# A change to a kernel

A Trainium2 kernel in raw Bass. Each change is traced through the code before it is run; then its result is given, and at the end why.

## The inputs

From the reference program:

~~~python
kernel_name = 'mk_xattn_seq_d1_seqx_r2_03d48e'
~~~

The reference program's inputs, by name, type and shape:

~~~text
x: float32 [4, 1024, 1024]
ctx_2048: float32 [4, 1601, 1024]
mask_Bx1xSxS2_ff0: float32 [4, 1, 1024, 1601]
L0_xattn_Wq: float32 [1024, 1024]
L0_xattn_bq: float32 [1024]
L0_xattn_Wk: float32 [1024, 256]
L0_xattn_bk: float32 [256]
L0_xattn_Wv: float32 [1024, 256]
L0_xattn_bv: float32 [256]
L0_xattn_Wo: float32 [1024, 1024]
L0_xattn_bo: float32 [1024]
L0_xattn_gamma: float32 [1024]
L0_xattn_beta: float32 [1024]
~~~

## The kernel

This version passes the check below. Parts that the changes do not touch are left out, as marked.

~~~python
from contextlib import ExitStack
import numpy as np
import concourse.bass as bass
from concourse import mybir
F32 = mybir.dt.float32
F32R = mybir.dt.float32r
ALU = mybir.AluOpType
ACT = mybir.ActivationFunctionType
P = 128
B, L, H = 4, 1024, 1024
S = 1601
NH, KVH, HD = 32, 8, 32
G = NH // KVH
KV = KVH * HD
KT = H // P
SCALE = float(HD) ** -0.5
EPS = 1e-6
XC = 512
NXC = B * L // XC
NCC = -(-B * S // XC)
LQ = 512
NLQ = B * L // LQ
NSTEP = NLQ * KVH
ST = -(-S // P)
SLAST = S - (ST - 1) * P
STACK = 3 * HD
# ... lines 27 to 37 stand in the diff
    mask_flat = mask.rearrange("b o l s -> (b o l) s")
    out_flat = out.rearrange("b l h -> (b l) h")
    q_dram = nc.dram_tensor("q_parts", [NLQ, KVH, 2, P, LQ], F32, kind="Internal").ap()
    k_dram = nc.dram_tensor("k_parts", [2, KV, B * S], F32, kind="Internal").ap()
    v_dram = nc.dram_tensor("v_rows", [B * S, KV], F32, kind="Internal").ap()
    a_dram = nc.dram_tensor("weighted", [NSTEP, P, LQ], F32, kind="Internal").ap()
    d_dram = nc.dram_tensor("denominators", [NSTEP, G, LQ], F32, kind="Internal").ap()
    r_dram = nc.dram_tensor("reciprocals", [NSTEP, G, LQ], F32, kind="Internal").ap()
    with ExitStack() as whole:
        ident = whole.enter_context(nc.sbuf_tensor("ident", [P, P], F32))
        mask_size = whole.enter_context(nc.sbuf_tensor("mask_size", [P, MT], F32))
        project(nc, x_flat, ctx_flat, mask_flat, wq, bq, wk, bk, wv, bv, q_dram, k_dram, v_dram, ident, mask_size)
        wo_early = whole.enter_context(nc.sbuf_tensor("wo_early", [P, EARLY, H], F32))
        attend(nc, mask_flat, q_dram, k_dram, v_dram, a_dram, d_dram, ident, mask_size, wo, wo_early)
        output(nc, x_flat, wo, wo_early, bo, gamma, beta, a_dram, d_dram, r_dram, out_flat)
def project(nc, x_flat, ctx_flat, mask_flat, wq, bq, wk, bk, wv, bv, q_dram, k_dram, v_dram, ident, mask_size):
    XG, KG = KT, KV // P
    CG = KG + XC // P
    BESIDE = {"x": [(t,) for t in range(KT)], "ctx": [(0, 1), (2, 3), (4,), (5,), (6,), (7,)]}
    HALF = H // 2
# ... lines 58 to 60 left out
    def sums(kind, c):
        return c * CG if kind == "ctx" else c * XG + NCC * CG
# ... lines 63 to 66 left out
    def bank(kind, par, g):
        return ((par * CG if kind == "ctx" else NCC * CG) + g) % 4
    def final(kind, c):
# ... lines 70 to 81 left out
    with ExitStack() as held:
        def sb(name, shape, dt=F32):
            return held.enter_context(nc.sbuf_tensor(name, shape, dt))
        def sem(name):
            return held.enter_context(nc.semaphore(name))
# ... lines 87 to 101 left out
        turned = [held.enter_context(nc.psum_tensor(f"turned{i}", [P, XC], F32)) for i in range(2)]
# ... lines 103 to 114 left out
        turn_done = sem("turn_done")
# ... lines 116 to 123 left out
        mask_in = [sem(f"mask_tile_in{i}") for i in range(2)]
# ... lines 125 to 130 left out
        def _(sp):
            def load(kind, c, half):
                u = chunk(kind, c)
                if not (isinstance(u, int) and u == 0):
                    sp.wait_ge(turn_done, u * KT + (half - 1) * KT // 2)
                src, first = (ctx_flat, start(c)) if kind == "ctx" else (x_flat, c * XC)
                cols = slice(half * HALF, (half + 1) * HALF)
                sp.dma_start(rows[:, :, cols], src[bass.ds(first, XC), cols].rearrange("(t p) h -> p t h", p=P)).then_inc(rows_in[half], 16)
            def load_mask(c, j):
                tile = c * MPC + j
                sp.wait_ge(mask_sized, tile + 1)
                sp.dma_start(landing[:, j % 2 * S:(j % 2 + 1) * S], mask_flat[bass.ds(tile * P, P), :]).then_inc(mask_in[j % 2], 16)
# ... lines 143 to 161 left out
        def _(pe):
            pe.sem_inc(sum_done, 1)
            pe.wait_ge(ident_done, 1)
            def turn(u, t):
# ... lines 166 to 168 left out
                for a in range(XC // P):
                    last = nc.tensor.transpose(turned[t % 2][:, a * P:(a + 1) * P], rows[:, a, t * P:(t + 1) * P], ident[:])
                last.then_inc(turn_done, 1)
            def three(acc, pairs):
                for n, (lhs, rhs) in enumerate(pairs):
                    last = nc.tensor.matmul(acc, lhs, rhs, start=(n == 0), stop=(n == len(pairs) - 1))
                last.then_inc(sum_done, 1)
            def step(kind, c, par):
                u = chunk(kind, c)
                hi, lo = t_hi[par], t_lo[par]
                for g, beside in enumerate(BESIDE[kind]):
# ... lines 180 to 184 left out
                    pe.wait_ge(sum_read, sums(kind, c) + (g + 1))
# ... lines 186 to 208 left out
        def _(act):
# ... lines 210 to 217 left out
            def split_weights_hi(pieces):
                for n in pieces:
                    act.wait_ge(w_in[n % LAND], n // LAND * 16 + 16)
                    nc.scalar.copy(w_pieces[n][1], landed(n)).then_inc(w_hi_done, 1)
            load_weights(range(LAND))
            def split_hi(u, t, par):
                act.wait_ge(turn_done, u * KT + (t + 1))
                nc.scalar.copy(t_hi[par][:, t, :], turned[t % 2][:]).then_inc(hi_done, 1)
# ... lines 226 to 255 left out
        def _(dve):
            dve.sem_inc(lo_done, 2)
            dve.sem_inc(sum_read, 4)
            dve.sem_inc(mask_sized, 2)
            def split_lo(u, t, par):
                dve.wait_ge(hi_done, u * KT + (t + 1))
                nc.vector.tensor_tensor(t_lo[par][:, t, :], turned[t % 2][:], t_hi[par][:, t, :].bitcast(F32), ALU.subtract).then_inc(lo_done, 1)
            def split_weights_lo(pieces):
                for n in pieces:
                    _, hi, lo = w_pieces[n]
# ... lines 266 to 268 left out
            def look_through(c, j):
                dve.wait_ge(mask_in[j % 2], c * (8 * MPC) + (j // 2 + 1) * 16)
                dve.sem_inc(mask_seen, 1)
                nc.vector.tensor_reduce(mask_size[:, bass.ds(c * MPC + j, 1)], landing[:, j % 2 * S:(j % 2 + 1) * S], mybir.AxisListType.X, ALU.max,
                                        apply_absolute_value=True).then_inc(mask_sized, 1)
            def step(kind, c, par):
                u, n0 = chunk(kind, c), sums(kind, c)
                for g, beside in enumerate(BESIDE[kind]):
# ... lines 277 to 291 left out
                    else:
# ... lines 293 to 295 left out
                        nc.vector.tensor_tensor(v_out[j % 2][:], acc[:, 0:KV], bv_row[:], ALU.add).then_inc(sum_read, 1)
# ... lines 297 to 307 left out
        def _(pool):
            nc.gpsimd.memset(ident[:], 0.0).then_inc(ident_zero, 1)
# ... lines 310 to 312 left out
            for i in range(2):
                pool.sem_inc(part_free[i], 1)
                pool.sem_inc(v_free[i], 1)
            def step(kind, c, par):
                p0 = parts(kind, c)
                for g in range(XG if kind == "x" else KG):
                    pool.wait_ge(part_lo, p0 + (g + 1))
                    for n, part in enumerate((o_hi, o_lo)):
                        if kind == "x":
                            dst = q_dram[bass.ds(c, 1), g, n].rearrange("a p l -> (a p) l")
                        else:
                            dst = k_dram[n, g * P:(g + 1) * P, bass.ds(start(c), XC)]
                        pool.dma_start(dst, part[g % 2][:].bitcast(F32)).then_inc(part_stored, 16)
                    pool.wait_ge(part_stored, p0 * 32 + 32 * (g + 1))
                    pool.sem_inc(part_free[g % 2], 1)
                if kind == "ctx":
                    for j in range(XC // P):
                        pool.wait_ge(sum_read, sums(kind, c) + (KG + j + 1 + 4))
                        pool.dma_start(v_dram[bass.ds(start(c) + j * P, P), :], v_out[j % 2][:]).then_inc(v_stored, 16)
                        pool.wait_ge(v_stored, c * (16 * XC // P) + 16 * (j + 1))
                        pool.sem_inc(v_free[j % 2], 1)
            all_chunks(pool, step)
def attend(nc, mask_flat, q_dram, k_dram, v_dram, a_dram, d_dram, ident, mask_size, wo, wo_early):
    QUAD = 4
# ... lines 337 to 364 stand in the diff
    with ExitStack() as held:
        def sb(name, shape, dt=F32):
            return held.enter_context(nc.sbuf_tensor(name, shape, dt))
# ... lines 368 to 392 stand in the diff
        flag_done = sem("flag_done")
        mask_in = [sem(f"mask_in{i}") for i in range(NLT)]
# ... lines 395 to 405 stand in the diff
        lo_copied = sem("shift_lo_copied")
        shift_in = [sem(f"shift_in{i}") for i in range(QB)]
# ... lines 408 to 413 stand in the diff
        denom_copied = sem("denom_copied")
        wo_in = sem("wo_early_in")
        sync_seen = sem("sync_seen")
        mixed_stored = [sem(f"mixed_stored{i}") for i in range(2)]
        denom_stored = [sem(f"denom_stored{i}") for i in range(2)]
        LOGITS0, MIX0, MAX0 = QB * ST * G, QB * ST, 2 * NROW
        block = held.enter_context(nc.Block())
        @block.sync
        def _(sp):
            sp.wait_ge(flag_done, 1)
            any_mask = sp.value_load(flag[0:1, 0:1], min_val=0, max_val=1)
            def load_step(b, lq, n):
                a, j = b * NB + lq, n % QB
                step = a * KVH + n
                sp.wait_ge(logit_done, step * (ST * G) + ST * G)
                sp.sem_inc(sync_seen, 1)
                for r, part in enumerate((0, 1, 0)):
                    src = q_dram[bass.ds(a, 1), n, part].rearrange("a (h d) l -> (a d) h l", d=HD)
                    sp.dma_start(q_sb[j][r * HD:(r + 1) * HD].bitcast(F32), src).then_inc(qk_in[j], 16)
                for r, part in enumerate((0, 0, 1)):
                    src = k_dram[part, n * HD:(n + 1) * HD, bass.ds(b * S, S)]
                    sp.dma_start(k_sb[j][r * HD:(r + 1) * HD, 0:S].bitcast(F32), src).then_inc(qk_in[j], 16)
                sp.wait_ge(mix_done, step * ST + ST)
                sp.sem_inc(sync_seen, 1)
# ... lines 438 to 450 stand in the diff
                    sp.sem_inc(sync_seen, 1)
                    for lt in range(NLT):
                        sp.dma_start(mask_exp[:, lt, :], mask_flat[bass.ds(a * LQ + lt * P, P), :]).then_inc(mask_exp_in, 16)
            def shift(step, j):
                sp.wait_ge(lo_copied, step + 1)
                sp.sem_inc(sync_seen, 1)
                for r in range(2):
                    sp.dma_start(q_sb[j][STACK + r:STACK + r + 1].bitcast(F32).rearrange("a h (t l) -> a (h t) l", l=P),
                                 parts_t[:, r, :].bitcast(F32)).then_inc(shift_in[j], 16)
            def store(step, par):
# ... lines 461 to 466 stand in the diff
            def batch(b, first=False, last=False):
                for lq in range(NB):
                    for n in range(KVH):
                        a = b * NB + lq
                        step = a * KVH + n
                        if n == 0:
                            load_mask_exp(a)
                        ahead = lq * KVH + n + 3
                        if ahead < NB * KVH:
                            load_step(b, ahead // KVH, ahead % KVH)
                        elif not last:
                            load_step(b + 1, 0, ahead % KVH)
                        if not (first and lq == 0 and n == 0):
# ... lines 480 to 501 stand in the diff
            batch(0, first=True)
            with sp.Fori(1, B - 1) as b:
# ... lines 504 to 525 stand in the diff
                    first = weights[buffer(s, POOL[0])]
# ... lines 527 to 651 stand in the diff
                steps(True)
            with pe.Else():
                steps(False)
# ... lines 655 to 694 stand in the diff
                if m == NROW + 3:
                    copy_lo(0)
            quad_steps(0, first=True)
            with dve.Fori(1, NQUAD - 1) as quad:
                quad_steps(quad)
            quad_steps(NQUAD - 1, last=True)
        @block.scalar
        def _(act):
# ... lines 703 to 723 stand in the diff
                nc.scalar.copy(mixed_sb[s % 2][:], mixed[:]).then_inc(mixed_copied, 1)
# ... lines 725 to 743 stand in the diff
                quad_steps(quad)
            quad_steps(NQUAD - 1, last=True)
            copy_mixed(NQUAD - 1, QUAD - 1)
            copy_denominators(NQUAD - 1, QUAD - 1)
def output(nc, x_flat, wo, wo_early, bo, gamma, beta, a_dram, d_dram, r_dram, out_flat):
    NT = OQ // P
    NOB = B * L // OQ
    RING = 2 * NT
    with ExitStack() as held:
        def sb(name, shape, dt=F32):
            return held.enter_context(nc.sbuf_tensor(name, shape, dt))
        def sem(name):
            return held.enter_context(nc.semaphore(name))
        wo_late = sb("wo_late", [P, KVH - EARLY, H])
        wo_hi, wo_lo = sb("wo_hi", [P, KVH, H], F32R), sb("wo_lo", [P, KVH, H], F32R)
        bo_row, gamma_row, beta_row = sb("bo_row", [P, H]), sb("gamma_row", [P, H]), sb("beta_row", [P, H])
        a_in = [sb(f"a_in{i}", [P, KVH, OQ]) for i in range(2)]
        r_in = [sb(f"r_in{i}", [P, KVH, OQ]) for i in range(2)]
        dens = [sb(f"dens{i}", [P, steps * G * LQ // P]) for i, steps in enumerate((KVH, NSTEP - KVH))]
        a_hi = [sb(f"a_hi{i}", [P, KVH, OQ], F32R) for i in range(2)]
        a_lo = [sb(f"a_lo{i}", [P, KVH, OQ], F32R) for i in range(2)]
        total = [sb(f"total{i}", [P, H]) for i in range(RING)]
# ... lines 766 to 769 left out
        acc = [held.enter_context(nc.psum_tensor(f"acc{i}", [P, 2, 512], F32)) for i in range(RING)]
        rows_in = sem("rows_const_in")
        w_in = [sem(f"wo_in{k}") for k in range(EARLY, KVH)]
# ... lines 773 to 781 left out
        total_done = sem("total_done")
# ... lines 783 to 787 left out
        final = sem("final")
# ... lines 789 to 795 left out
        def _(sp):
# ... lines 797 to 805 left out
            def load_weighted(i, j):
                cols = slice(j * OQ, (j + 1) * OQ)
                sp.dma_start(a_in[j][:], a_dram[bass.ds(i * KVH, KVH), :, cols].rearrange("k p l -> p k l")).then_inc(a_landed[j], 16)
            def load_reciprocals(i, j):
                cols = slice(j * OQ, (j + 1) * OQ)
                for h in range(G):
                    sp.dma_start(r_in[j][h * HD:(h + 1) * HD], r_dram[bass.ds(i * KVH, KVH), h, cols].partition_broadcast(HD)).then_inc(a_landed[j], 16)
# ... lines 813 to 816 left out
            def load_x(i, j, first=False):
                for t in range(NT):
                    if not first:
                        sp.wait_ge(stored[j * NT + t], i * 16)
                    sp.dma_start(total[j * NT + t][:], x_flat[rows_of(i, j, t), :]).then_inc(x_landed[j * NT + t], 16)
# ... lines 822 to 838 left out
        def _(pe):
            pe.sem_inc(proj_done, 2 * NT)
            with pe.Fori(0, NOB // 2) as i:
                for j in range(2):
                    pe.wait_ge(a_lo_done, i * 2 + (j + 1))
                    for t in range(NT):
                        pe.wait_ge(total_done, i * RING + (j * NT + t + 1))
                        cols = slice(t * P, (t + 1) * P)
                        for n in range(2):
                            out_cols = slice(n * 512, (n + 1) * 512)
                            for k in range(KVH):
                                if t == 0 and n == 0:
                                    pe.wait_ge(w_lo_done, k + 1)
                                for m, (a, w) in enumerate(((a_hi[j], wo_hi), (a_lo[j], wo_hi), (a_hi[j], wo_lo))):
                                    last = nc.tensor.matmul(acc[j * NT + t][:, n, :], a[:, k, cols], w[:, k, out_cols], start=(k == 0 and m == 0), stop=(k == KVH - 1 and m == 2))
                        last.then_inc(proj_done, 1)
        @block.scalar
        def _(act):
            def split_weights(slices):
                for k in slices:
                    if k >= EARLY:
                        act.wait_ge(w_in[k - EARLY], 16)
                    nc.scalar.copy(wo_hi[:, k, :], raw(k)).then_inc(w_hi_done, 1)
            for k in range(EARLY, KVH):
                act.dma_start(raw(k), wo[k * P:(k + 1) * P, :]).then_inc(w_in[k - EARLY], 16)
            def split_hi(i, j):
                act.wait_ge(normed_done, i * 2 + (j + 1))
                act.wait_ge(proj_done, i * RING + (j * NT + NT))
                nc.scalar.copy(a_hi[j][:], a_in[j][:]).then_inc(a_hi_done, 1)
# ... lines 868 to 883 left out
        def _(dve):
            dve.sem_inc(total_done, RING)
# ... lines 886 to 892 left out
            def normalise(i, j):
                dve.wait_ge(a_landed[j], i * (16 + 16 * G) + (16 + 16 * G))
# ... lines 895 to 898 left out
            def norm(i, j):
                for t in range(NT):
# ... lines 901 to 904 left out
                    nc.vector.tensor_tensor(total[r][:].rearrange("p (c n) -> p c n", c=2), acc[r][:], total[r][:].rearrange("p (c n) -> p c n", c=2), ALU.add).then_inc(total_done, 1)
                    dve.wait_ge(total_done, n + (RING + 1))
                    for c in range(2):
                        nc.vector.bn_stats(stats[r][:, c, :], total[r][:, c * 512:(c + 1) * 512]).then_inc(chain, 1)
# ... lines 909 to 931 left out
        def _(pool):
# ... lines 933 to 970 left out
~~~

## The check

Each version is built for the chip and then run in the instruction-level simulator with its race detector on. The run must end, and the outputs must be finite and agree with the reference within bounds. A version can fail by a data race, a semaphore race, a deadlock, NaN or inf, wrong values, a read of memory that it has not written, or a refusal by the build. The simulator fills memory that was never written with NaN and refuses most reads of bytes that still belong to an earlier tile.

## Change 1, to the kernel above

~~~diff
--- before.py
+++ after.py
@@ -27,11 +27,10 @@
 SHIFT = STACK + 2
 OQ = 256
 MT = B * L // P
-EARLY = 3
+EARLY = 1
 FMAX = 3.0e38
 FAR = 1.0e37
-SPAD = 1604
-HALVES = ((0, 400, 400), (800, 1202, 402))
+HALVES = ((0, 400, 400), (800, S - 402, 402))
 def xattn_program(nc, x, ctx_kv, mask, wq, bq, wk, bk, wv, bv, wo, bo, gamma, beta, out):
     x_flat = x.rearrange("b l h -> (b l) h")
     ctx_flat = ctx_kv.rearrange("b s h -> (b s) h")
@@ -337,28 +336,44 @@
     NQUAD = NSTEP // QUAD
     NROW = G * LQ // P
     LEAD = 6
-    LAG = 2
-    POOL = (0, 1, 3, 4, 6, 7, 8, 9, 10)
-    REST = tuple(st for st in range(ST) if st not in POOL)
+    REST = (2, 5, 8, 11)
+    POOL = tuple(st for st in range(ST) if st not in REST)
     RINGS = (4, 2)
-    SUMS_AT = 2
-    DENSE = [st == SUMS_AT or (st - LAG) % ST in REST for st in range(ST)]
-    TURN_AT = 10
-    PACE = [(1, 1, 0, 1) if DENSE[st] else (1, 0, 0, 1) if st == TURN_AT else (1, int(st == 9), 1, 0) for st in range(ST)]
-    LO_AT = sum(map(sum, PACE[:TURN_AT]))
-    assert sum(map(sum, PACE)) == 2 * NROW
-    assert DENSE[LAG] and DENSE[(ST - 1 + LAG) % ST]
-    MIXED_AT, DENOM_AT = 2, 3
+    BASES = 2
     NPOOL = len(POOL) - 1
+    ORDER = "LMSLSLLMSLSLLMSLLSLMSLLSLLSLMSLLSLMSLLSLLSLMSLLSLMSLLSLLSLMSLLSLPMLSLSLLMSLSLTLSLMLSLLSLLSLMSLSLLLS"
+    FIRST_MIX = 2
+    LO_AT = 25
+    assert [ORDER.count(k) for k in "LSMTP"] == [ST * G, 2 * NROW, ST, 1, 1]
+    BANKS = 3
+    USES = [k for k in ORDER if k in "LTP"]
+    assert len(USES) % BANKS == 0
+    TURN, SUMS = USES.index("T"), USES.index("P")
     QB = 4
     NLT = LQ // P
     NB = L // LQ
+    def exists(step, u):
+        k = USES[u]
+        return -1 <= step < NSTEP - 1 if k == "T" else step >= (k == "P")
+    def bank_before(step, u):
+        while True:
+            u -= BANKS
+            if u < 0:
+                step, u = step - 1, u + len(USES)
+            if step < -1:
+                return None
+            if exists(step, u):
+                return step, u
     def ring(st):
-        return (POOL, RINGS[0], 0) if st in POOL else (REST, RINGS[1], RINGS[0])
+        return (POOL, RINGS[0], BASES) if st in POOL else (REST[1:], RINGS[1], BASES + RINGS[0])
     def buffer(s, st):
+        if st == REST[0]:
+            return s % BASES
         tiles, size, first = ring(st)
         return first + (s * len(tiles) + tiles.index(st)) % size
     def tile_before(s, st):
+        if st == REST[0]:
+            return s - BASES, st
         tiles, size, _ = ring(st)
         n = s * len(tiles) + tiles.index(st) - size
         return n // len(tiles), tiles[n % len(tiles)]
@@ -368,25 +383,23 @@
         def sem(name):
             return held.enter_context(nc.semaphore(name))
         q_sb = [sb(f"q_sb{i}", [SHIFT, G, LQ], F32R) for i in range(QB)]
-        k_sb = [sb(f"k_sb{i}", [SHIFT, SPAD], F32R) for i in range(QB)]
+        k_sb = [sb(f"k_sb{i}", [SHIFT, S], F32R) for i in range(QB)]
         v_sb = [sb(f"v_sb{i}", [P, ST, HD]) for i in range(QB)]
-        mask_max = sb("mask_max", [P, NLT, SPAD])
+        mask_max = sb("mask_max", [P, NLT, S])
         mask_exp = sb("mask_exp", [P, NLT, S])
-        masked_row = [sb(f"masked_row{i}", [P, 2 * HALVES[i][2]]) for i in range(2)]
-        half_max = sb("half_max", [P, 2])
+        half_max = [sb(f"half_max{i}", [P, G, NLT, 2]) for i in range(2)]
         row_max = [sb(f"row_max{i}", [P, G, NLT]) for i in range(2)]
         parts_t = sb("parts_t", [NROW, 2, P], F32R)
-        weights = [sb(f"weights{i}", [P, G, LQ]) for i in range(sum(RINGS))]
+        weights = [sb(f"weights{i}", [P, G, LQ]) for i in range(BASES + sum(RINGS))]
         sum_pool = [sb(f"sum_pool{i}", [P, G, LQ]) for i in range(2)]
         ones = sb("ones", [P, HD])
         mixed_sb = [sb(f"mixed_sb{i}", [P, LQ]) for i in range(2)]
         denom_sb = [sb(f"denom_sb{i}", [P, LQ]) for i in range(2)]
-        count = sb("count", [P, 1])
+        count = half_max[0][:, 0, 0, 0:1]
         flag = sb("flag", [1, 1], mybir.dt.int32)
         score = [held.enter_context(nc.psum_tensor(f"score{i}", [P, 2, 512], F32)) for i in range(2)]
-        logit = [held.enter_context(nc.psum_tensor(f"logit{i}", [P, LQ], F32)) for i in range(2)]
+        logit = [held.enter_context(nc.psum_tensor(f"logit{i}", [P, LQ], F32)) for i in range(BANKS)]
         mixed = held.enter_context(nc.psum_tensor("mixed", [P, LQ], F32))
-        denom = held.enter_context(nc.psum_tensor("denom", [P, LQ], F32))
         const_done = sem("const_done")
         count_done = sem("count_done")
         total_done = sem("count_total")
@@ -395,11 +408,12 @@
         mask_ready = [sem(f"mask_ready{i}") for i in range(NLT)]
         mask_exp_in = sem("mask_exp_in")
         mask_exp_seen = sem("mask_exp_seen")
+        mask_max_seen = sem("mask_max_seen")
         mask_exp_ready = sem("mask_exp_ready")
         qk_in = [sem(f"qk_in{i}") for i in range(QB)]
         v_in = [sem(f"v_in{i}") for i in range(QB)]
         score_done = sem("score_done")
-        half_seen = sem("half_seen")
+        row_done = sem("row_max_done")
         max_done = sem("max_done")
         turn_done = sem("maxima_turned")
         hi_copied = sem("shift_hi_copied")
@@ -408,6 +422,9 @@
         logit_done = sem("logit_done")
         exp_done = sem("exp_done")
         pool_added = sem("pool_added")
+        pool_seen = sem("pool_seen")
+        rest_added = sem("rest_added")
+        rest_merged = sem("rest_merged")
         mix_done = sem("mix_done")
         mixed_copied = sem("mixed_copied")
         denom_done = sem("denom_done")
@@ -438,13 +455,12 @@
                 cols = slice(n * HD, (n + 1) * HD)
                 sp.dma_start(v_sb[j][:, 0:ST - 1, :], v_dram[bass.ds(b * S, (ST - 1) * P), cols].rearrange("(t p) d -> p t d", p=P)).then_inc(v_in[j], 16)
                 sp.dma_start(v_sb[j][0:SLAST, ST - 1, :], v_dram[bass.ds(b * S + (ST - 1) * P, SLAST), cols]).then_inc(v_in[j], 16)
-            def load_mask(a, lt):
-                sp.wait_ge(max_done, a * (2 * NROW * KVH) + 2 * G * (lt + 1))
-                sp.sem_inc(sync_seen, 1)
-                sp.dma_start(mask_max[:, lt, 0:S], mask_flat[bass.ds(a * LQ + lt * P, P), :]).then_inc(mask_in[lt], 16)
-            def mask_landed(a, lt):
-                sp.wait_ge(mask_in[lt], a * 16 + 16)
-                sp.sem_inc(mask_ready[lt], KVH // QUAD)
+            def load_mask_max(a):
+                with sp.If(any_mask > 0):
+                    for lt in range(NLT):
+                        sp.wait_ge(max_done, a * (2 * NROW * KVH) + 2 * G * (lt + 1))
+                        sp.sem_inc(sync_seen, 1)
+                        sp.dma_start(mask_max[:, lt, :], mask_flat[bass.ds(a * LQ + lt * P, P), :]).then_inc(mask_in[lt], 16)
             def load_mask_exp(a):
                 with sp.If(any_mask > 0):
                     sp.wait_ge(logit_done, a * (KVH * ST * G) + LOGITS0)
@@ -461,6 +477,7 @@
                 sp.wait_ge(mixed_copied, step + 1)
                 sp.sem_inc(sync_seen, 1)
                 sp.dma_start(a_dram[bass.ds(step, 1)].rearrange("a p l -> (a p) l"), mixed_sb[par][:]).then_inc(mixed_stored[par], 16)
+            def store_sums(step, par):
                 sp.wait_ge(denom_copied, step + 1)
                 sp.sem_inc(sync_seen, 1)
                 sp.dma_start(d_dram[bass.ds(step, 1)].rearrange("a h l -> (a h) l"), denom_sb[par][0:P:HD, :]).then_inc(denom_stored[par], 16)
@@ -480,22 +497,14 @@
                             store(step - 1, (n - 1) % 2)
                         final = last and lq == NB - 1
                         if n == KVH - 2 and not final:
-                            for lt in range(NLT - 1):
-                                load_mask(a + 1, lt)
-                            for lt in range(2):
-                                mask_landed(a + 1, lt)
-                            load_mask(a + 1, NLT - 1)
+                            load_mask_max(a + 1)
+                        if not (first and lq == 0 and n == 0):
+                            store_sums(step - 1, (n - 1) % 2)
                         if not (final and n == KVH - 1):
                             shift(step + 1, (n + 1) % QB)
-                        if n == KVH - 2 and not final:
-                            for lt in range(2, NLT):
-                                mask_landed(a + 1, lt)
             load_step(0, 0, 0)
-            for lt in range(NLT):
-                load_mask(0, lt)
+            load_mask_max(0)
             load_step(0, 0, 1)
-            for lt in range(NLT):
-                mask_landed(0, lt)
             load_step(0, 0, 2)
             shift(0, 0)
             sp.dma_start(wo_early[:], wo[0:EARLY * P].rearrange("(t p) n -> p t n", p=P)).then_inc(wo_in, 16)
@@ -504,22 +513,20 @@
                 batch(b)
             batch(B - 1, last=True)
             store(NSTEP - 1, 1)
+            store_sums(NSTEP - 1, 1)
             for i in range(2):
                 sp.wait_ge(mixed_stored[i], 16 + 16 * (NSTEP // 2))
                 sp.wait_ge(denom_stored[i], 16 + 16 * (NSTEP // 2))
             sp.wait_ge(wo_in, 16)
         @block.gpsimd
         def _(pool):
-            nc.gpsimd.memset(mask_max[:, :, S:SPAD], -FMAX).then_inc(const_done, 1)
-            pool.wait_ge(const_done, 1)
             nc.gpsimd.memset(ones[:], 1.0).then_inc(const_done, 1)
             for i, k in enumerate(k_sb):
-                pool.wait_ge(const_done, 2 + 2 * i)
-                nc.gpsimd.memset(k[0:STACK, S:SPAD].bitcast(F32), 0.0).then_inc(const_done, 1)
-                pool.wait_ge(const_done, 3 + 2 * i)
+                pool.wait_ge(const_done, 1 + i)
                 nc.gpsimd.memset(k[STACK:SHIFT, :].bitcast(F32), 1.0).then_inc(const_done, 1)
             def add(quad, s, n):
                 step, st = quad * QUAD + s, POOL[n + 1]
+                w = min(P, S - st * P)
                 pool.wait_ge(exp_done, quad * (QUAD * ST * G) + (s * ST + st + 1) * G)
                 if n == 0:
                     pool.wait_ge(denom_done, step + 1)
@@ -527,125 +534,172 @@
                 else:
                     pool.wait_ge(pool_added, step * NPOOL + n)
                     first = sum_pool[s % 2]
-                nc.gpsimd.tensor_tensor(sum_pool[s % 2][:], first[:], weights[buffer(s, st)][:], ALU.add).then_inc(pool_added, 1)
+                nc.gpsimd.tensor_tensor(sum_pool[s % 2][0:w], first[0:w], weights[buffer(s, st)][0:w], ALU.add).then_inc(pool_added, 1)
+            def add_rest(quad, s, k):
+                step, st = quad * QUAD + s, REST[k]
+                pool.wait_ge(exp_done, quad * (QUAD * ST * G) + (s * ST + st + 1) * G)
+                if k == 1:
+                    pool.wait_ge(mix_done, quad * (QUAD * ST) + (s * ST + REST[0] + 1 + MIX0))
+                else:
+                    pool.wait_ge(rest_added, step * (16 * (len(REST) - 1)) + 16 * (k - 1))
+                pool.sem_inc(pool_seen, 1)
+                pool.dma_start(weights[buffer(s, REST[0])][:], weights[buffer(s, st)][:], accum_op=ALU.add).then_inc(rest_added, 16)
+            def merge(step, s):
+                pool.wait_ge(pool_added, step * NPOOL + NPOOL)
+                pool.wait_ge(rest_added, step * (16 * (len(REST) - 1)) + 16 * (len(REST) - 1))
+                pool.sem_inc(pool_seen, 1)
+                pool.dma_start(sum_pool[s % 2][:], weights[buffer(s % QUAD, REST[0])][:], accum_op=ALU.add).then_inc(rest_merged, 16)
+            def sums(quad, s, first=False):
+                for n in range(NPOOL):
+                    for k, st in enumerate(REST):
+                        if k and POOL[n] < st < POOL[n + 1]:
+                            add_rest(quad, s, k)
+                    add(quad, s, n)
+                    if n == 0 and not first:
+                        merge(quad * QUAD + (s - 1), s - 1)
             pool.wait_ge(flag_done, 1)
             any_mask = pool.value_load(flag[0:1, 0:1], min_val=0, max_val=1)
-            with pool.Fori(0, NLQ) as a:
+            def clamp_max(a, lts):
+                for lt in lts:
+                    pool.wait_ge(mask_in[lt], a * 16 + 16)
+                    pool.sem_inc(mask_max_seen, 1)
+                    nc.gpsimd.tensor_scalar(mask_max[:, lt, :], mask_max[:, lt, :], -FAR, None, ALU.max).then_inc(mask_ready[lt], KVH // QUAD)
+            def clamp_exp(a):
+                pool.wait_ge(mask_exp_in, a * (16 * NLT) + 16 * NLT)
+                pool.sem_inc(mask_exp_seen, 1)
+                nc.gpsimd.tensor_scalar(mask_exp[:], mask_exp[:], -FAR, None, ALU.max).then_inc(mask_exp_ready, KVH // QUAD)
+            def queries(a, first=False, final=False):
                 with pool.If(any_mask > 0):
-                    pool.wait_ge(mask_exp_in, a * (16 * NLT) + 16 * NLT)
-                    pool.sem_inc(mask_exp_seen, 1)
-                    nc.gpsimd.tensor_scalar(mask_exp[:], mask_exp[:], -FAR, None, ALU.max).then_inc(mask_exp_ready, KVH // QUAD)
-                for q in range(KVH // QUAD):
-                    for s in range(QUAD):
-                        for n in range(NPOOL):
-                            add(a * (KVH // QUAD) + q, s, n)
+                    clamp_exp(a)
+                for n in range(KVH):
+                    if n >= KVH - 2 and not final:
+                        with pool.If(any_mask > 0):
+                            clamp_max(a + 1, range(0, 2) if n == KVH - 2 else range(2, NLT))
+                    sums(a * (KVH // QUAD) + n // QUAD, n % QUAD, first and n == 0)
+            with pool.If(any_mask > 0):
+                clamp_max(0, range(NLT))
+            queries(0, first=True)
+            with pool.Fori(1, NLQ - 1) as a:
+                queries(a)
+            queries(NLQ - 1, final=True)
+            merge(NSTEP - 1, QUAD - 1)
         @block.tensor
         def _(pe):
             pe.sem_inc(logit_done, LOGITS0)
             pe.sem_inc(mix_done, MIX0)
             pe.sem_inc(denom_done, 2)
-            pe.wait_ge(const_done, 2 + 2 * QB)
+            pe.wait_ge(const_done, 1 + QB)
             pe.wait_ge(count_done, 2)
-            nc.tensor.matmul(denom[0:1, 0:1], count[:], ones[:, 0:1], start=True, stop=True).then_inc(total_done, 1)
-            def scores(quad, m, j):
+            nc.tensor.matmul(mixed[0:1, 0:1], count, ones[:, 0:1], start=True, stop=True).then_inc(total_done, 1)
+            def scores(quad, m, j, masked):
                 buf, k = m // NROW % QB, m % NROW
                 lt, h = k // G, k % G
                 if k == 0 and j == 0:
                     pe.wait_ge(qk_in[buf], quad * 96 + 96 * (m // (NROW * QUAD) + 1))
                 if not (isinstance(quad, int) and quad * QUAD * NROW + m == 0):
                     pe.wait_ge(max_done, quad * (2 * QUAD * NROW) + (2 * m + j - 1 + MAX0))
+                if masked and h == 0 and j == 0:
+                    pe.wait_ge(mask_ready[lt], quad + (m // (QUAD * NROW) + 1))
                 s0, s1, w = HALVES[j]
                 for c, start in enumerate((s0, s1)):
-                    last = nc.tensor.matmul(score[j][:, c, 0:w], q_sb[buf][0:STACK, h, lt * P:(lt + 1) * P], k_sb[buf][0:STACK, start:start + w], start=True, stop=True)
+                    last = nc.tensor.matmul(score[j][:, c, 0:w], q_sb[buf][0:STACK, h, lt * P:(lt + 1) * P], k_sb[buf][0:STACK, start:start + w], start=True, stop=not masked, skip_group_check=masked)
+                    if masked:
+                        last = nc.tensor.matmul(score[j][:, c, 0:w], ident[:], mask_max[:, lt, start:start + w], start=False, stop=True, skip_group_check=True)
                 last.then_inc(score_done, 1)
+            def bank_free(quad, s, u):
+                step = quad * QUAD + s
+                before = bank_before(step if isinstance(step, int) else QUAD + s, u)
+                if before is None:
+                    return
+                if not isinstance(step, int):
+                    before = before[0] - QUAD, before[1]
+                    base = quad
+                else:
+                    base = 0
+                bs, bu = before
+                if USES[bu] == "L":
+                    n = bs * (ST * G) + USES[:bu].count("L")
+                    pe.wait_ge(exp_done, base * (QUAD * ST * G) + (n + 1))
+                elif USES[bu] == "T":
+                    pe.wait_ge(lo_copied, base * QUAD + (bs + 2))
+                else:
+                    pe.wait_ge(denom_copied, base * QUAD + bs)
             def turn(quad, s):
                 step = quad * QUAD + s
-                pe.wait_ge(max_done, step * (2 * NROW) + (2 * NROW + MAX0))
+                pe.wait_ge(row_done, step + 1)
                 if not (isinstance(step, int) and step == 0):
-                    pe.wait_ge(exp_done, quad * (QUAD * ST * G) + (((s - 1) * ST + TURN_AT) * G + 3))
-                nc.tensor.transpose(logit[0][0:NROW, 0:P], row_max[s % 2][:].rearrange("p h t -> p (h t)"), ident[:]).then_inc(turn_done, 1)
-            def logits(quad, s, st, h, masked):
-                n = (s * ST + st) * G + h
+                    bank_free(quad, s - 1, TURN)
+                nc.tensor.transpose(logit[TURN % BANKS][0:NROW, 0:P], row_max[s % 2][:].rearrange("p h t -> p (h t)"), ident[:]).then_inc(turn_done, 1)
+            def logits(quad, s, u, masked):
+                n = USES[:u].count("L")
+                st, h = n // G, n % G
                 if st == 0 and h == 0:
                     pe.wait_ge(shift_in[s], quad * 32 + 32)
                     if masked:
                         pe.wait_ge(mask_exp_ready, quad + 1)
-                if not (isinstance(quad, int) and quad == 0 and n < 2):
-                    pe.wait_ge(exp_done, quad * (QUAD * ST * G) + (n - 1))
-                if st == TURN_AT + 1 and h == 0:
-                    step = quad * QUAD + s
-                    pe.wait_ge(lo_copied, NSTEP if isinstance(step, int) and step == NSTEP - 1 else step + 2)
+                bank_free(quad, s, u)
                 w = min(P, S - st * P)
                 keys = slice(st * P, st * P + w)
-                bank = logit[h % 2]
+                bank = logit[u % BANKS]
                 last = nc.tensor.matmul(bank[0:w, :], k_sb[s][:, keys], q_sb[s][:, h, :], start=True, stop=not masked, skip_group_check=masked)
                 if masked:
                     for lt in range(NLT):
                         last = nc.tensor.matmul(bank[0:w, lt * P:(lt + 1) * P], mask_exp[:, lt, keys], ident[:], start=False, stop=(lt == NLT - 1), skip_group_check=True)
                 last.then_inc(logit_done, 1)
-            def sum_heads(out, lhs, rhs, w, start, stop, a=0, b=LQ):
+            def sum_heads(out, lhs, rhs, w, start, stop):
                 for h in range(G):
-                    last = nc.tensor.matmul(out[h * HD:(h + 1) * HD, a:b], lhs, rhs[0:w, h, a:b], start=start, stop=stop, skip_group_check=b - a < LQ)
+                    last = nc.tensor.matmul(out[h * HD:(h + 1) * HD, :], lhs, rhs[0:w, h, :], start=start, stop=stop)
                 return last
-            def mix(quad, tile, a=0, b=LQ):
+            def mix(quad, tile):
                 s, st = tile // ST % QUAD, tile % ST
-                if a == 0:
-                    if st == 0:
-                        pe.wait_ge(v_in[s], quad * 32 + 32)
-                        if not (isinstance(quad, int) and quad * QUAD + s == 0):
-                            pe.wait_ge(mixed_copied, quad * QUAD + s)
-                    pe.wait_ge(exp_done, quad * (QUAD * ST * G) + (tile + 1) * G)
-                w = min(P, S - st * P)
-                last = sum_heads(mixed, v_sb[s][0:w, st, :], weights[buffer(s, st)], w, st == 0, st == ST - 1, a, b)
-                if b == LQ:
-                    last.then_inc(mix_done, 1)
-            def total(quad, tile):
-                s, st = tile // ST % QUAD, tile % ST
-                if st == REST[0] and not (isinstance(quad, int) and quad * QUAD + s == 0):
-                    pe.wait_ge(denom_copied, quad * QUAD + s)
+                if st == 0:
+                    pe.wait_ge(v_in[s], (quad + tile // (QUAD * ST)) * 32 + 32)
+                    if not (isinstance(quad, int) and quad * QUAD + s == 0):
+                        pe.wait_ge(mixed_copied, quad * QUAD + s)
                 pe.wait_ge(exp_done, quad * (QUAD * ST * G) + (tile + 1) * G)
                 w = min(P, S - st * P)
-                sum_heads(denom, ones[0:w, :], weights[buffer(s, st)], w, st == REST[0], False)
-            def denominators(step, par):
-                pe.wait_ge(pool_added, step * NPOOL + NPOOL)
-                sum_heads(denom, ones[:], sum_pool[par], P, False, True).then_inc(denom_done, 1)
+                sum_heads(mixed, v_sb[s][0:w, st, :], weights[buffer(s, st)], w, st == 0, st == ST - 1).then_inc(mix_done, 1)
+            def denominators(step, s):
+                pe.wait_ge(rest_merged, step * 16 + 16)
+                sum_heads(logit[SUMS % BANKS], ones[:], sum_pool[s % 2], P, True, True).then_inc(denom_done, 1)
             def quad_steps(quad, masked, first=False, last=False):
                 for s in range(QUAD):
-                    k = 0
-                    for st in range(ST):
-                        tile = s * ST + st
-                        for h in range(G):
-                            logits(quad, s, st, h, masked)
-                            if h == 1:
-                                if st == SUMS_AT and not (first and s == 0):
-                                    denominators(quad * QUAD + (s - 1), (s - 1) % 2)
-                                if (tile - LAG) % ST in REST and not (first and tile < LAG):
-                                    total(quad, tile - LAG)
-                            if h == 2 and DENSE[st] and not (first and tile < LAG):
-                                mix(quad, tile - LAG)
-                            if h == G - 1 and st == TURN_AT and not (last and s == QUAD - 1):
+                    u = k = 0
+                    tile = s * ST - FIRST_MIX
+                    for work in ORDER:
+                        if work == "L":
+                            logits(quad, s, u, masked)
+                        elif work == "T":
+                            if not (last and s == QUAD - 1):
                                 turn(quad, s + 1)
-                            for _ in range(PACE[st][h]):
-                                m = NROW * (s + 1) + LEAD + k // 2
-                                if not (last and m >= QUAD * NROW):
-                                    scores(quad, m, k % 2)
-                                k += 1
-                            if h % 2 and not DENSE[st] and not (first and tile < LAG):
-                                mix(quad, tile - LAG, h // 2 * LQ // 2, (h // 2 + 1) * LQ // 2)
+                        elif work == "P":
+                            if not (first and s == 0):
+                                bank_free(quad, s, u)
+                                denominators(quad * QUAD + (s - 1), s - 1)
+                        elif work == "M":
+                            if not (first and tile < 0):
+                                mix(quad, tile)
+                            tile += 1
+                        else:
+                            m = NROW * (s + 1) + LEAD + k // 2
+                            if not (last and m >= QUAD * NROW):
+                                scores(quad, m, k % 2, masked)
+                            k += 1
+                        u += work in "LTP"
             def steps(masked):
                 for m in range(NROW + LEAD):
                     for j in range(2):
-                        scores(0, m, j)
+                        scores(0, m, j, masked)
                     if m == NROW + 1:
                         turn(0, 0)
                 quad_steps(0, masked, first=True)
                 with pe.Fori(1, NQUAD - 1) as quad:
                     quad_steps(quad, masked)
                 quad_steps(NQUAD - 1, masked, last=True)
-                for tile in range(QUAD * ST - LAG, QUAD * ST):
-                    total(NQUAD - 1, tile)
+                for tile in range(QUAD * ST - FIRST_MIX, QUAD * ST):
                     mix(NQUAD - 1, tile)
-                denominators(NSTEP - 1, 1)
+                pe.wait_ge(exp_done, NSTEP * ST * G)
+                denominators(NSTEP - 1, QUAD - 1)
             pe.wait_ge(flag_done, 1)
             any_mask = pe.value_load(flag[0:1, 0:1], min_val=0, max_val=1)
             with pe.If(any_mask > 0):
@@ -655,40 +709,33 @@
         @block.vector
         def _(dve):
             dve.sem_inc(max_done, MAX0)
-            nc.vector.tensor_reduce(count[:], mask_size[:], mybir.AxisListType.X, ALU.max).then_inc(count_done, 1)
+            nc.vector.tensor_reduce(count, mask_size[:], mybir.AxisListType.X, ALU.max).then_inc(count_done, 1)
             dve.wait_ge(count_done, 1)
-            nc.vector.tensor_scalar(count[:], count[:], 0.0, None, ALU.not_equal).then_inc(count_done, 1)
+            nc.vector.tensor_scalar(count, count, 0.0, None, ALU.not_equal).then_inc(count_done, 1)
             dve.wait_ge(total_done, 1)
-            nc.vector.tensor_scalar(flag[:], denom[0:1, 0:1], 0.0, None, ALU.not_equal).then_inc(flag_done, 1)
-            dve.wait_ge(const_done, 2 + 2 * QB)
+            nc.vector.tensor_scalar(flag[:], mixed[0:1, 0:1], 0.0, None, ALU.not_equal).then_inc(flag_done, 1)
+            dve.wait_ge(const_done, 1 + QB)
             def maxima(quad, m, j):
                 k = m % NROW
-                lt, h = k // G, k % G
                 n = quad * (2 * QUAD * NROW) + 2 * m
-                if h == 0 and j == 0:
-                    dve.wait_ge(mask_ready[lt], quad + (m // (QUAD * NROW) + 1))
                 dve.wait_ge(score_done, n + (j + 1))
-                if j:
-                    dve.wait_ge(max_done, n + (1 + MAX0))
-                dve.sem_inc(half_seen, 1)
-                s0, _, w = HALVES[j]
-                half, whole = half_max[:, m % 2:m % 2 + 1], row_max[m // NROW % 2][:, h, lt:lt + 1]
-                nc.vector.tensor_tensor_reduce(
-                    masked_row[j][:].rearrange("p (c s) -> p c s", c=2), score[j][:, :, 0:w],
-                    mask_max[:, lt, s0:s0 + 2 * w].rearrange("p (c s) -> p c s", c=2), 1.0,
-                    half if j else -FMAX, ALU.add, ALU.max, whole if j else half).then_inc(max_done, 1)
+                nc.vector.tensor_reduce(half_max[m // NROW % 2][:, k % G, k // G, j:j + 1], score[j][:, :, 0:HALVES[j][2]], mybir.AxisListType.XY, ALU.max).then_inc(max_done, 1)
+                if k == NROW - 1 and j:
+                    step, par = quad * QUAD + m // NROW, m // NROW % 2
+                    dve.wait_ge(max_done, n + (2 + MAX0))
+                    nc.vector.tensor_reduce(row_max[par][:], half_max[par][:], mybir.AxisListType.X, ALU.max).then_inc(row_done, 1)
             def copy_lo(step):
                 dve.wait_ge(hi_copied, step + 1)
-                nc.vector.scalar_tensor_tensor(out=parts_t[:, 1, :], in0=logit[0][0:NROW, 0:P], scalar=-1.0, in1=parts_t[:, 0, :].bitcast(F32),
+                nc.vector.scalar_tensor_tensor(out=parts_t[:, 1, :], in0=logit[TURN % BANKS][0:NROW, 0:P], scalar=-1.0, in1=parts_t[:, 0, :].bitcast(F32),
                                                op0=ALU.mult, op1=ALU.subtract).then_inc(lo_copied, 1)
             def quad_steps(quad, first=False, last=False):
                 for s in range(QUAD):
                     for k in range(2 * NROW):
                         m = NROW * (s + 1) + LEAD + k // 2
+                        if k == LO_AT and not (last and s == QUAD - 1):
+                            copy_lo(quad * QUAD + (s + 1))
                         if not (last and m >= QUAD * NROW):
                             maxima(quad, m, k % 2)
-                        if k == LO_AT and not (last and s == QUAD - 1):
-                            copy_lo(quad * QUAD + (s + 1))
             for m in range(NROW + LEAD):
                 for j in range(2):
                     maxima(0, m, j)
@@ -703,21 +750,27 @@
             for i in range(2):
                 act.sem_inc(mixed_stored[i], 16)
                 act.sem_inc(denom_stored[i], 16)
-            def exponents(quad, s, st, h):
-                n = (s * ST + st) * G + h
+            def exponents(quad, s, u):
+                n = USES[:u].count("L")
+                st, h = n // G, n % G
                 before, old = tile_before(s, st)
                 if h == 0 and not (isinstance(quad, int) and quad == 0 and before < 0):
-                    act.wait_ge(mix_done, quad * (QUAD * ST) + (before * ST + old + 1 + MIX0))
-                    if old in POOL:
-                        act.wait_ge(pool_added, quad * (QUAD * NPOOL) + (before * NPOOL + max(POOL.index(old), 1)))
-                act.wait_ge(logit_done, quad * (QUAD * ST * G) + (n + 1 + LOGITS0))
+                    if st == REST[0]:
+                        act.wait_ge(rest_merged, quad * (16 * QUAD) + (16 * before + 16))
+                    else:
+                        act.wait_ge(mix_done, quad * (QUAD * ST) + (before * ST + old + 1 + MIX0))
+                        if old in POOL:
+                            act.wait_ge(pool_added, quad * (QUAD * NPOOL) + (before * NPOOL + max(POOL.index(old), 1)))
+                        else:
+                            act.wait_ge(rest_added, quad * (QUAD * 16 * (len(REST) - 1)) + 16 * (before * (len(REST) - 1) + REST.index(old)))
+                act.wait_ge(logit_done, quad * (QUAD * ST * G) + ((s * ST + st) * G + h + 1 + LOGITS0))
                 w = min(P, S - st * P)
-                nc.scalar.activation(weights[buffer(s, st)][0:w, h, :], logit[h % 2][0:w, :], ACT.Exp).then_inc(exp_done, 1)
+                nc.scalar.activation(weights[buffer(s, st)][0:w, h, :], logit[u % BANKS][0:w, :], ACT.Exp).then_inc(exp_done, 1)
             def copy_hi(step, before, uses):
                 act.wait_ge(turn_done, step + 1)
                 if before is not None:
                     act.wait_ge(shift_in[before], uses)
-                nc.scalar.mul(parts_t[:, 0, :], logit[0][0:NROW, 0:P], -1.0).then_inc(hi_copied, 1)
+                nc.scalar.mul(parts_t[:, 0, :], logit[TURN % BANKS][0:NROW, 0:P], -1.0).then_inc(hi_copied, 1)
             def copy_mixed(quad, s):
                 act.wait_ge(mix_done, quad * (QUAD * ST) + ((s + 1) * ST + MIX0))
                 act.wait_ge(mixed_stored[s % 2], quad * 32 + (16 * (s // 2) + 16))
@@ -725,19 +778,22 @@
             def copy_denominators(quad, s):
                 act.wait_ge(denom_done, quad * QUAD + (s + 3))
                 act.wait_ge(denom_stored[s % 2], quad * 32 + (16 * (s // 2) + 16))
-                nc.scalar.copy(denom_sb[s % 2][:], denom[:]).then_inc(denom_copied, 1)
+                nc.scalar.copy(denom_sb[s % 2][:], logit[SUMS % BANKS][:]).then_inc(denom_copied, 1)
             def quad_steps(quad, first=False, last=False):
                 for s in range(QUAD):
-                    for st in range(ST):
-                        for h in range(G):
-                            exponents(quad, s, st, h)
-                            if h == 0 and not (first and s == 0):
-                                if st == MIXED_AT:
-                                    copy_mixed(quad, s - 1)
-                                if st == DENOM_AT:
-                                    copy_denominators(quad, s - 1)
-                        if st == TURN_AT and not (last and s == QUAD - 1):
+                    u = mixes = 0
+                    for work in ORDER:
+                        if work == "L":
+                            exponents(quad, s, u)
+                        elif work == "T" and not (last and s == QUAD - 1):
                             copy_hi(quad * QUAD + (s + 1), s, quad * 32 + 32)
+                        elif work == "P" and not (first and s == 0):
+                            copy_denominators(quad, s - 1)
+                        elif work == "M":
+                            mixes += 1
+                            if mixes == FIRST_MIX and not (first and s == 0):
+                                copy_mixed(quad, s - 1)
+                        u += work in "LTP"
             copy_hi(0, None, 0)
             quad_steps(0, first=True)
             with act.Fori(1, NQUAD - 1) as quad:
~~~

### Trace

1. The diff, in order.
- Constants: `EARLY` 3 to 1, `SPAD` gone, `HALVES[1]` now (800, 1199, 402).
- `attend` header: `REST = (2, 5, 8, 11)`, the other nine tiles in `POOL`, `BASES = 2`, `ORDER`, and `BANKS = 3` with `exists` and `bank_before`.
- Buffers: `weights` 6 to 8, `half_max` [P, 4, 4, 2] twice, `masked_row` and `denom` gone, `count` a view of `half_max[0]`.
- New semaphores: `mask_max_seen`, `row_done`, `pool_seen`, `rest_added`, `rest_merged`.
- Sync: `load_mask_max` under If, `store_sums` split from `store`.
- Pool: accumulating DMAs `add_rest` and `merge`, and the clamps.
- PE: mask added in `scores`, three logit banks, order from `ORDER`.
- DVE: plain maxima plus a row reduce. ACT: new waits and banks.

2. Space. PSUM: `score` 2x2, `logit` 3, `mixed` 1, eight banks exactly. SBUF bytes per partition: ident 512, mask_size 128, wo_early 4096, q 32768, k 4x6404=25616, v 6656, masks 2x25616=51232, half_max 256, row_max 128, parts_t 1024, weights 65536, sum_pool 16384, ones 128, mixed_sb and denom_sb 8192, flag 4. The sum is 212660. The limit is about 208 KiB, so about 200 remain. Rounding each tensor to 32 bytes adds 112+32+28=172, giving 212832. It fits; a coarser rounding of 64 would not, and the allocator is not printed. In `output`, wo_late grows by what wo_early loses.

3. `ORDER` counted by hand: 52 L, 32 S, 13 M, one P after L34, one T after L40 and S25. USES has 54 entries; SUMS=34 (bank 1), TURN=41 (bank 2). 54 divides by 3, so banks keep their phase.

4. Is each bank free before reuse? Use u=44 follows T at 41 and waits `lo_copied` of `bs + 2`: the turn in step bs is for step bs+1, so bs+2 copies. Use 37 follows P and waits `denom_copied` of bs, right since P in step bs handles bs-1. At step 0, u=2 steps back through 53, 50, 47, 44 (absent) to T at step -1 and waits `lo_copied` 1. At step 0, P does not exist and use 37 falls to use 31. The last turn's absence at step 63 is covered by integer steps. `turn` calls `bank_free(quad, s - 1, TURN)`: before is u=38, exp 38. Correct. The tail waits for every exponent.

5. Does each mix find its weights already asked for? M number i handles tile i-3: M3 after L7 takes tile 0 (L4), M5 after L15 takes tile 2 (L12), M9 after L31 takes tile 6 (L28), M13 after L48 takes tile 10 (L44). All precede.

6. The weights rings. POOL is 9 tiles over 4 slots, REST[1:] 3 over 2, bases by s%2; 36, 12 and 4 divide evenly, so a quad keeps its phase. Exponents for st=6 reuse tile 0's slot and wait `mix_done` and `pool_added` 1 of this step. For st=11 the old tile is 5, and `rest_added` 16*(before*3+1) is awaited along with its mix. For st=2 the wait is `rest_merged` 16*(step-1), that is merges 0..step-2; the merge follows the adds, which follow the base's mix. No writer outruns a reader.

7. Accumulating DMAs. The Trainium skill's DMA page says an accumulate reads its destination and writes later with nothing holding the bytes, so the earlier DMA's semaphore must be awaited. `add_rest` k=2,3 wait for 16*(k-1) of this step. k=1 waits only `mix_done` of tile 2; could the previous step's k=3 be in flight on the same semaphore? `merge` of the previous step, at n=0, waits `rest_added` in full, and k=1 comes at n=3. Closed. Successive merges: `add` n=0 waits `denom_done`, which follows the previous `rest_merged`. The issuer is gpsimd, which accumulation requires; a row is 2048 fp32, equal to the CCE maximum the page gives.

8. Are the summed bytes all written? `sum_pool` is filled on 128 rows at n=0; tile 12 adds 65 rows only, `w = min(P, S - st * P)`. REST tiles are full. The denominator matmul over 128 rows reads written data. `sum_pool[s % 2]` is refilled after `denom_done` reaches step+1, meaning step-2 was summed.

9. Maxima. `half_max` view is [P, 1]; XY reduces two banks' 402 columns; 1199..1600 overlaps 1199..1201 harmlessly under max. The row reduce waits `max_done` n+2+MAX0, so all 32 entries landed. `count` shares bytes with `half_max[0]`: DVE awaits `total_done` before going on, so the PE read is over. Overwriting `half_max` two steps later is ordered through `row_done`, the turn and `score_done`. `row_max` reuse follows `copy_lo`. `mixed[0:1, 0:1]` is read by DVE before `flag_done`, which PE awaits before mixing.

10. Can PE, DVE and ACT block? `copy_lo` stands before k=25; T follows S25, which is k=24, and needs row maxima of k≤19. ACT turns after L40. The chain is open. P needs merge(step-1), issued after `add` n=0 of this step, needing exponents of tile 1 only. Closed.

11. Can the masked path block? At step 6 of a query block, pool clamps lt 0,1 before `sums`; tile 6's exponents (L25) need that `sums`. The loads for lt 0,1 need step 7's maxima for m≤7, k≤3, S4, well before L25. Had lt 3 been needed, S20 stands after L31 and it would jam, but `range(2, NLT)` is clamped at step 7. There S5 needs lt 2, behind sums(6), which needs only step 6's exponents and mixes. Open. S21 of step 6 needs lt 0, already clamped. Reload of `mask_max` waits max_done (a+1)*256+8(lt+1), exactly the reads of step 7.

12. Constants: pool raises `const_done` to 5, PE and DVE await 1+QB=5. `k_sb` columns 0..1600 are all loaded. The F32R moving operand now starts at column 1199, element aligned at 4796 bytes with an even width; the SBUF page asks only that alignment. `raw` in `output` is left out; printed lines use `EARLY` consistently.

13. Weighing: no ordering fault is met. The riskiest access is the accumulate into the base tile, closed by `mix_done` with the `merge` wait on `rest_added`. Residual risk is the small SBUF margin and an unseen builder rule on the odd F32R start. The forecast is a pass.

Verdict before the run: it passes the check (chance of passing: 79 in 100).

### Result

The version passed the check. It also gave the right result on a Trainium2 chip.

## Why change 1 passed

A near version deadlocked:

~~~text
DeadlockException: Deadlock detected!
simulate(): machine quiescent with 42 timeline(s) still parked — deadlock:
  core 0 I-19243: parked on SemWait { wait: SyncWait { sync_type: semaphore, id: 157, ant_name: Some("shift_lo_copied"), wait_mode: sem_ge_imm, wait_value: Some(65), wait_reg: None }, receive_overhead_ns: 29 }
  core 0 I-22635: parked on SemWait { wait: SyncWait { sync_type: semaphore, id: 162, ant_name: Some("logit_done"), wait_mode: sem_ge_imm, wait_value: Some(3527), wait_reg: None }, receive_overhead_ns: 8 }
~~~

From that version to this one:

~~~diff
--- before.py
+++ after.py
@@ -354,6 +354,6 @@
     NB = L // LQ
     def exists(step, u):
-        n, k = step * len(USES) + u, USES[u]
-        return n >= 0 and not (k == "P" and step == 0) or k == "T" and step == -1
+        k = USES[u]
+        return -1 <= step < NSTEP - 1 if k == "T" else step >= (k == "P")
     def bank_before(step, u):
         while True:
~~~

The place that the near version broke is the bank rotation at the end, where an occupant of a logit bank does not exist. Step 63 has no turn, since `if not (last and s == QUAD - 1)` skips it, so `copy_lo` runs only 64 times, for steps 0 to 63.

In the near version `exists(63, 41)` was true. `bank_before(63, 44)` therefore returned the turn, and `pe.wait_ge(lo_copied, base * QUAD + (bs + 2))` asked for 63+2=65. The message shows that wait, `shift_lo_copied` at 65. The other wait, `logit_done` 3527, is 208+63*52+43: the exponent of the step's 43rd logit, which is use 44, held up by PE.

The passing version has `return -1 <= step < NSTEP - 1 if k == "T" else step >= (k == "P")`. Use 41 is now absent at step 63, the search falls back to use 38, and the wait is on `exp_done` 3276+38=3314, which is reached. Last-quad steps are integers, so the test sees the real 63; loop quads stand in steps 4 to 7, where the turn exists.

The rule comes from the code: a wait value must not exceed the increments that will be issued. The message confirms it.

The trace in hindsight. The forecast was right. Step 4 decided it with "The last turn's absence at step 63 is covered by integer steps", true, but it neither quoted `step < NSTEP - 1` nor ran use 44 of step 63; step 13 named another access as riskiest.

Step 10, "needing exponents of tile 1 only", is false: `add` at n=0 also waits `denom_done`, and `merge` waits `pool_added` and `rest_added`. Step 11, "needs only step 6's exponents and mixes", is false likewise: sums(6) includes step 5's merge and the denominators of step 4. All of that is earlier work, so both conclusions stand. Step 7, "k=1 waits only `mix_done` of tile 2", leaves out the `exp_done` wait that `add_rest` makes for every k; its conclusion stands too.

Step 2 rested on an unprinted allocator, and step 12 on a left-out `raw` and an odd F32R start; the build and the chip run settle these for this kernel.

To carry over. When a rotation of PSUM banks computes its waits from the previous occupant, evaluate it at the first and last steps, where an occupant is skipped, and compare each wait value with the number of increments actually issued.
